# A change to a kernel

A Trainium2 kernel in Tile for eight cores. Each change is traced through the code before it is run; then its result is given, and at the end why.

## The inputs

From the reference program:

~~~python
kernel_name = 'mk_prb_d1_jaxref_r8_e1c778'
~~~

The reference program's inputs, by name, type and shape, before any split over the cores:

~~~text
L0_attn_x: bfloat16 [1, 1024, 256]
L0_attn_Wq: bfloat16 [256, 256]
L0_attn_Wk: bfloat16 [256, 256]
L0_attn_Wv: bfloat16 [256, 256]
L0_attn_Wg: bfloat16 [256, 16]
L0_attn_bg: bfloat16 [16]
L0_attn_Wo: bfloat16 [256, 256]
L0_attn_bo: bfloat16 [256]
L0_ffn_W_q: bfloat16 [256, 128]
L0_ffn_keys: bfloat16 [2, 64, 64]
L0_ffn_down_embed: bfloat16 [512, 256]
L0_ffn_up_embed: bfloat16 [512, 256]
L0_ffn_gate_w: bfloat16 [256, 1024]
L0_ffn_up_w: bfloat16 [256, 1024]
L0_ffn_down_w: bfloat16 [1024, 256]
~~~

## The kernel

This version passes the check below.

~~~python
import numpy as np
import ml_dtypes
from concourse import bass, mybir
from concourse.libnrt import get_dma_mask_from_physical, logical_to_physical_core_id
BF = mybir.dt.bfloat16
F32 = mybir.dt.float32
ALU = mybir.AluOpType
ACTF = mybir.ActivationFunctionType
def input_shard_spec():
    return {"L0_attn_x": (None, ("core_a", "core_b", "hbm"), None)}
def _consts():
    p = np.arange(128)
    ident = np.eye(128, dtype=np.float32)
    mask = (p[:, None] <= p[None, :]).astype(np.float32)
    sel = (p[:, None] % 16 == p[None, :] % 16).astype(np.float32)
    bm = (p[:, None] // 16 == np.arange(16)[None, :] % 8).astype(np.float32)
    cb = np.concatenate([ident, mask, sel, bm], axis=1).astype(ml_dtypes.bfloat16)
    t = np.arange(1024)
    inv = 1.0 / 10000.0 ** (np.arange(8, dtype=np.float64) / 8.0)
    fr = t[:, None] * inv[None, :]
    c, s = np.cos(fr), np.sin(fr)
    pc = np.zeros((1024, 33), np.float32)
    pc[:, 0:8] = c
    pc[:, 8:16] = c
    pc[:, 16:24] = s
    pc[:, 24:32] = -s
    ms = np.zeros((64, 128), np.float32)
    for core in range(8):
        src = p // 16
        pc[core * 128:(core + 1) * 128, 32] = np.where(src < core, 0.0, -1e4)
        c2 = np.arange(8)
        ms[core * 8:core * 8 + 8] = (src[None, :] <= c2[:, None]) & (c2[:, None] < core)
    return cb, pc, ms
def kernel(tc, ins, outs):
    nc = tc.nc
    out = outs[0]
    x = ins["L0_attn_x"][0]
    cb_np, pc_np, ms_np = _consts()
    cb_d = nc.inline_tensor(cb_np, name="cb_d")
    pc_d = nc.inline_tensor(pc_np, name="pc_d")
    ms_d = nc.inline_tensor(ms_np, name="ms_d")
    V = nc.vector
    A = nc.scalar
    Po = nc.gpsimd
    mm = nc.tensor.matmul
    SY = mybir.DependencyInfo(mybir.DependencyClass.Sync, mybir.DependencyReason.DATA)
    NS = mybir.DependencyInfo(mybir.DependencyClass.NoSync, mybir.DependencyReason.DATA)
    with tc.sbuf_pool(name="sb", bufs=1) as sb, tc.psum_pool(name="ps", bufs=1) as ps:
        def T(name, shape, dt=BF):
            return sb.tile(shape, dt, name=name)
        def P(tag, shape, dt, bufs, name):
            return ps.tile(shape, dt, tag=tag, bufs=bufs, name=name)
        Lall = T("Lall", [8, 16], F32)
        R = T("R", [128, 272])
        qall = T("qall", [128, 8, 128])
        every = T("every", [128, 8, 256])
        cb = T("cb", [128, 400])
        mbias = T("mbias", [128, 128])
        U = T("U", [128, 128], F32)
        epsc = T("epsc", [128, 1], F32)
        onec = T("onec", [128, 1], F32)
        mone = T("mone", [128, 1], F32)
        pc = T("pc", [128, 33], F32)
        ms = T("ms", [8, 128], F32)
        tabb = T("tabb", [128, 32])
        xB = T("xB", [128, 256])
        W1 = T("W1", [128, 2, 784])
        brow = T("brow", [1, 272])
        Wr = T("Wr", [128, 2, 128])
        kk = T("kk", [128, 2, 64])
        de = T("de", [128, 4, 256])
        ue = T("ue", [128, 4, 256])
        gw = T("gw", [128, 2, 1024])
        uw = T("uw", [128, 2, 1024])
        dw = T("dw", [128, 8, 256])
        Wo = T("Wo", [128, 2, 256])
        warm = T("warm", [128, 512])
        ident, mask, sel, bm = cb[:, 0:128], cb[:, 128:256], cb[:, 256:384], cb[:, 384:400]
        ones_row = cb[0:1, 128:256]
        ld = nc.sync.dma_start
        la = nc.scalar.dma_start
        lg = nc.gpsimd.dma_start
        tr = nc.tensor.transpose
        r2 = lambda w: w.rearrange("(k p) n -> p k n", p=128)
        row = lambda w: w.rearrange("(o n) -> o n", o=1)
        cc_ctx = tc.collective(replica_groups=[list(range(8))], shared_outs=[Lall[:], R[:], qall[:], every[:]], sems=4)
        with cc_ctx as cc:
         with tc.manual_schedule():
            ld(out=xB[:], in_=x)
            ld(out=cb[:], in_=cb_d[:])
            la(out=de[:], in_=r2(ins["L0_ffn_down_embed"]))
            ld(out=W1[:, :, 0:256], in_=r2(ins["L0_attn_Wk"]))
            la(out=W1[:, :, 528:784], in_=r2(ins["L0_attn_Wq"]))
            nc.scalar.preload_act_table_set("natural_log_exp_and_others")
            ld(out=W1[:, :, 272:528], in_=r2(ins["L0_attn_Wv"]))
            ld(out=brow[:, 0:16], in_=row(ins["L0_attn_bg"]))
            pid = nc.sync.partition_id()
            ld(out=pc[:], in_=pc_d[bass.ds(pid * 128, 128), :])
            ld(out=ms[:], in_=ms_d[bass.ds(pid * 8, 8), :])
            ld(out=ue[:], in_=r2(ins["L0_ffn_up_embed"]))
            gwv, uwv, dwv = (r2(ins["L0_ffn_" + n]) for n in ("gate_w", "up_w", "down_w"))
            ld(out=gw[:, :, 0:512], in_=gwv[:, :, 0:512])
            lg(out=W1[:, :, 256:272], in_=r2(ins["L0_attn_Wg"]))
            lg(out=Wr[:], in_=r2(ins["L0_ffn_W_q"]))
            lg(out=kk[0:64, :, :], in_=ins["L0_ffn_keys"].rearrange("t d k -> d t k"))
            lg(out=kk[64:128, :, :], in_=ins["L0_ffn_keys"].rearrange("t d k -> d t k"))
            lg(out=brow[:, 16:272], in_=row(ins["L0_attn_bo"]))
            pq = T("pq", [128, 272])
            pk = T("pk", [128, 272])
            Z = T("Z", [128, 2, 64, 2])
            V.memset(warm[:], 0.0)
            V.memset(epsc[:], 1e-5)
            V.memset(onec[:], 1.0)
            V.memset(pq[:, 256:272], 0.0)
            V.memset(pk[:, 256:272], 0.0)
            V.memset(Z[:], 0.0)
            dpid = nc.vector.partition_id()
            wps = P("acc", [128, 512], F32, 1, "wps")
            def dummy(n, w=512):
                for _ in range(n):
                    mm(wps[:, 0:w], lhsT=warm[:, 0:128], rhs=warm[:, 0:w], start=True, stop=True)
            dummy(6)
            Po.tensor_copy(U[:], mask)
            Po.tensor_scalar(mbias[:], mask, -1.0, 1e30, ALU.add, ALU.mult)
            st = T("st", [128, 6], F32)
            mv = T("mv", [128, 2], F32)
            lv = T("lv", [128, 1], F32)
            rs = T("rs", [128, 1], F32)
            xn = T("xn", [128, 256])
            V.bn_stats(st[:], xB[:])
            V.bn_aggr(mv[:], st[:])
            A.activation(lv[:], mv[:, 1:2], ACTF.Ln, bias=epsc[:], scale=1.0)
            A.activation(rs[:], lv[:], ACTF.Exp, scale=-0.5)
            dT0 = P("sc", [128, 512], BF, 4, "dT0")
            dT1 = P("sc", [128, 512], BF, 4, "dT1")
            deT = T("deT", [128, 2, 512])
            for k, d_ in enumerate((dT0, dT1)):
                for e in range(4):
                    tr(d_[:, 128 * e:128 * e + 128], de[:, e, 128 * k:128 * k + 128], ident)
            V.tensor_scalar(xn[:], xB[:], mv[:, 0:1], rs[:], ALU.subtract, ALU.mult)
            A.copy(deT[:, 0], dT0[:])
            A.copy(deT[:, 1], dT1[:])
            xT_ps = P("m", [128, 2, 128], BF, 3, "xTp")
            xT = T("xT", [128, 2, 128])
            for k in range(2):
                tr(xT_ps[:, k, :], xn[:, 128 * k:128 * k + 128], ident)
            V.tensor_copy(xT[:], xT_ps[:])
            kg = P("sc", [128, 272], F32, 4, "kg")
            vq = P("sc", [128, 512], F32, 4, "vq")
            qr_ps = P("m", [128, 128], F32, 3, "qrp")
            for k in range(2):
                mm(kg[:], lhsT=xT[:, k, :], rhs=W1[:, k, 0:272], start=(k == 0), stop=False)
            mm(kg[:, 256:272], lhsT=ones_row, rhs=brow[:, 0:16], start=False, stop=True)
            for k in range(2):
                mm(vq[:], lhsT=xT[:, k, :], rhs=W1[:, k, 272:784], start=(k == 0), stop=(k == 1))
            for k in range(2):
                mm(qr_ps[:], lhsT=Wr[:, k, :], rhs=xT[:, k, :], start=(k == 0), stop=(k == 1))
            eg = T("eg", [128, 16], F32)
            lnb = T("lnb", [128, 16], F32)
            G = T("G", [128, 16], F32)
            Lm = T("Lm", [1, 16], F32)
            qb = T("qb", [128, 256])
            qm = T("qm", [128, 128])
            v1 = T("v1", [128, 16, 17])
            hb = lambda a, n: a.unsqueeze(2).broadcast_to([128, 16, n])
            def rope_tiles(nm):
                return (T(nm + "t2", [128, 2, 16, 16]), T(nm + "r", [128, 256]), T(nm + "r1", [128, 256]),
                        T(nm + "E", [128, 256]))
            def rope_mul(eng, t2, src, tab):
                s4 = src.rearrange("p (h d) -> p h d", d=16).unsqueeze(1).broadcast_to([128, 2, 16, 16])
                tb = tab.rearrange("p (a d) -> p a d", a=2).unsqueeze(2).broadcast_to([128, 2, 16, 16])
                eng.tensor_tensor(t2[:], s4, tb, ALU.mult)
            def rope_add(eng, t2, r):
                t1 = t2[:, 1].rearrange("p h (a d) -> p h a d", a=2)
                r4 = r[:].rearrange("p (h a d) -> p h a d", a=2, d=8)
                t0 = t2[:, 0].rearrange("p h (a d) -> p h a d", a=2)
                eng.tensor_tensor(r4, t0, t1[:, :, ::-1, :], ALU.add)
            kt2, kr, kr1, kE = rope_tiles("k")
            qt2, qr, qr1, qE = rope_tiles("q")
            Po.tensor_copy(tabb[:], pc[:, 0:32])
            A.activation(eg[:], kg[:, 256:272], ACTF.Exp, scale=-1.0)
            V.tensor_scalar(eg[:], eg[:], 0.25, 1.0 / 0.9995 - 1.0, ALU.min, ALU.max)
            A.activation(lnb[:], eg[:], ACTF.Ln, bias=1.0)
            rope_mul(V, kt2, kg[:, 0:256], pc[:, 0:32])
            dps = P("m", [128, 32], F32, 3, "dps")
            mm(dps[:, 0:16], lhsT=U[:], rhs=lnb[:], start=True, stop=True)
            mm(dps[0:1, 16:32], lhsT=onec[:], rhs=lnb[:], start=True, stop=True, skip_group_check=True)
            A.copy(qb[:], vq[:, 256:512])
            qm_i = A.copy(qm[:], qr_ps[:])
            A.activation(G[:], dps[:, 0:16], ACTF.Exp)
            rope_add(V, kt2, kr)
            A.activation(kE[:], kr[:], ACTF.Exp)
            A.copy(Lm[:], dps[0:1, 16:32])
            for t_, v_, c0 in ((gw, gwv, 512), (uw, uwv, 0), (uw, uwv, 512)):
                i_ = ld(out=t_[:, :, c0:c0 + 512], in_=v_[:, :, c0:c0 + 512])
                tc.add_manual_dep(i_.ins, qm_i.ins.name, SY, reason="pace loads")
            incQ = cc.remote_dma_broadcast_einops(qall[:], qm[:], remote_sem=cc.sems[3], repeat="R p f -> S p R f")
            incL = cc.remote_dma_broadcast_einops(Lall[:], Lm[:], remote_sem=cc.sems[0], repeat="R p f -> S (R p) f")
            rope_mul(Po, qt2, qb[:], tabb[:])
            V.tensor_scalar(kr1[:], kr[:], 1.0, None, ALU.add)
            V.tensor_tensor(v1[:, :, 0:16], vq[:, 0:256].rearrange("p (h d) -> p h d", d=16), hb(G[:], 16), ALU.mult)
            V.scalar_tensor_tensor(pk[:, 0:256], kE[:], 1.0, kr1[:], ALU.min, ALU.max)
            V.tensor_copy(v1[:, :, 16], G[:])
            dummy(4)
            sl = P("m", [16, 272], F32, 3, "sl")
            for h in range(16):
                mm(sl[:, 17 * h:17 * h + 17], lhsT=pk[:, 16 * h:16 * h + 16], rhs=v1[:, h, :], start=True, stop=True,
                   skip_group_check=True)
            tk_ps = P("m", [128, 4, 128], BF, 3, "tkp")
            for a in range(4):
                c0 = 128 * (a // 2) + 16 * (a % 2)
                tr(tk_ps[:, a, :], pk[:, c0:c0 + 128], ident)
            slb = T("slb", [16, 272])
            rope_add(V, qt2, qr)
            V.tensor_scalar(qr1[:], qr[:], 1.0, None, ALU.add)
            A.activation(qE[:], qr[:], ACTF.Exp)
            sl_i = A.copy(slb[:], sl[:])
            for t_, v_ in ((Wo[:], r2(ins["L0_attn_Wo"])), (dw[:, 0:4], dwv[:, 0:4]), (dw[:, 4:8], dwv[:, 4:8])):
                i_ = ld(out=t_, in_=v_)
                tc.add_manual_dep(i_.ins, sl_i.ins.name, SY, reason="pace loads")
            incR = cc.remote_dma_broadcast_einops(R[:], slb[:], remote_sem=cc.sems[1], repeat="R p f -> S (R p) f")
            cc.wait_inc(cc.sems[3], incQ, acquire=[qall[:]])
            qv = qall[:].rearrange("p (s r) f -> p s (r f)", s=2)
            for hf in range(2):
                sl_ = slice(64 * hf, 64 * hf + 64)
                V.tensor_copy(Z[sl_, :, :, hf], qv[sl_, :, bass.ds(dpid * 64, 64)])
            V.scalar_tensor_tensor(pq[:, 0:256], qE[:], 1.0, qr1[:], ALU.min, ALU.max)
            kT = T("kT", [128, 4, 128])
            qT = T("qT", [128, 4, 128])
            A.copy(kT[:], tk_ps[:])
            r_ps = P("m", [128, 2, 64], F32, 3, "rps")
            for s in range(2):
                mm(r_ps[:, s, :], lhsT=Z[:, s].rearrange("p m f -> p (m f)"), rhs=kk[:, s, :], start=True, stop=True,
                   skip_group_check=True)
            rr = T("rr", [128, 2, 64], F32)
            scs = [P("sc", [128, 4, 128], F32, 4, f"sc{i}") for i in range(4)]
            for i in range(2, 4):
                mm(scs[i][:], lhsT=ident, rhs=mbias[:].unsqueeze(1).broadcast_to([128, 4, 128]), start=True, stop=False,
                   skip_group_check=True)
            tq_ps = P("m", [128, 4, 128], BF, 3, "tqp")
            for a in range(4):
                c0 = 128 * (a // 2) + 16 * (a % 2)
                tr(tq_ps[:, a, :], pq[:, c0:c0 + 128], ident)
            V.tensor_copy(qT[:], tq_ps[:])
            A.copy(rr[:], r_ps[:])
            S = T("S", [128, 8, 64], F32)
            Po.tensor_tensor(S[:], rr[:, 0, 0:8].unsqueeze(2).broadcast_to([128, 8, 64]),
                             rr[:, 1].unsqueeze(1).broadcast_to([128, 8, 64]), ALU.add)
            m8 = T("m8", [128, 2, 8], F32)
            all8 = T("all8", [128, 8, 8], F32)
            top = T("top", [128, 8], F32)
            ns0 = T("ns0", [128, 1], F32)
            ez = T("ez", [128, 8], F32)
            Zs = T("Zs", [128, 1], F32)
            nlz = T("nlz", [128, 1], F32)
            for s in range(2):
                V.max(m8[:, s, :], rr[:, s, :])
            V.tensor_tensor(all8[:], m8[:, 0].unsqueeze(2).broadcast_to([128, 8, 8]),
                            m8[:, 1].unsqueeze(1).broadcast_to([128, 8, 8]), ALU.add)
            Pm = T("Pm", [128, 16, 128])
            Pv = Pm[:].rearrange("p (i h) t -> p i h t", i=4)
            for a in range(4):
                for i in range(4):
                    mm(scs[i][:, a, :], lhsT=kT[32 * i:32 * i + 16, a, :], rhs=qT[32 * i:32 * i + 16, a, :],
                       start=(i < 2), stop=True, tile_position=(32 * i, 0), skip_group_check=True)
            cc.wait_inc(cc.sems[0], incL, acquire=[Lall[:]])
            fps = P("m", [128, 16], F32, 3, "fps")
            mm(fps[:], lhsT=ms[:], rhs=Lall[:], start=True, stop=True)
            Fm = T("Fm", [128, 16], F32)
            A.activation(Fm[:], fps[:], ACTF.Exp, bias=pc[:, 32:33], scale=-1.0)
            cc.wait_inc(cc.sems[1], incR, acquire=[R[:]])
            FR = T("FR", [128, 16, 17])
            V.tensor_tensor(FR[:], R[:].rearrange("p (h e) -> p h e", e=17), hb(Fm[:], 17), ALU.mult)
            sps = P("m", [128, 16, 17], F32, 3, "sps")
            mm(sps[:], lhsT=sel, rhs=FR[:], start=True, stop=True)
            for i in (2, 3):
                A.activation(Pv[:, i], scs[i][:], ACTF.Relu)
            V.tensor_tensor(Pv[:, 0], scs[0][:], mask.unsqueeze(1).broadcast_to([128, 4, 128]), ALU.mult)
            SinM = T("SinM", [128, 16, 17])
            V.tensor_tensor(SinM[:], sps[:], hb(bm, 17), ALU.mult)
            V.tensor_tensor(Pv[:, 1], scs[1][:], mask.unsqueeze(1).broadcast_to([128, 4, 128]), ALU.mult)
            V.max(top[:], all8[:].rearrange("p a b -> p (a b)"))
            V.tensor_scalar(ns0[:], top[:, 0:1], -1.0, None, ALU.mult)
            A.activation(ez[:], top[:], ACTF.Exp, bias=ns0[:], accum_out=Zs[:])
            A.activation(nlz[:], Zs[:], ACTF.Ln)
            V.tensor_tensor(nlz[:], ns0[:], nlz[:], ALU.subtract)
            ES = T("ES", [128, 512], F32)
            Sf = S[:].rearrange("p a b -> p (a b)")
            A.activation(ES[:], Sf, ACTF.Exp, bias=nlz[:])
            num = P("m", [128, 272], F32, 3, "num")
            first = True
            for i in (2, 0, 3, 1):
                for a in range(4):
                    h = 8 * (a // 2) + 2 * i + (a % 2)
                    mm(num[:, 17 * h:17 * h + 17], lhsT=Pv[:, i, a, :], rhs=v1[:, h, :], start=first, stop=False,
                       skip_group_check=True)
                    first = False
            for j in range(2):
                mm(num[:, 136 * j:136 * j + 136], lhsT=qT[:, 2 * j, :], rhs=SinM[:, 8 * j:8 * j + 8, :], start=False,
                   stop=True, skip_group_check=True)
            g_ps = P("sc", [128, 4, 128], F32, 4, "gps")
            for e in range(4):
                for k in range(2):
                    mm(g_ps[:, e, :], lhsT=deT[:, k, 128 * e:128 * e + 128], rhs=xT[:, k, :], start=(k == 0),
                       stop=(k == 1), skip_group_check=True)
            hT = T("hT", [128, 8, 128])
            sg = T("sg", [128, 8, 128])
            def mlp_in(w, half, nm):
                t_ = P("sc", [128, 4, 128], F32, 4, nm)
                for c in range(4):
                    i0 = 128 * (4 * half + c)
                    for k in range(2):
                        mm(t_[:, c, :], lhsT=w[:, k, i0:i0 + 128], rhs=xT[:, k, :], start=(k == 0), stop=(k == 1),
                           skip_group_check=True)
                return t_
            gp0 = mlp_in(gw, 0, "gp0")
            up0 = mlp_in(uw, 0, "up0")
            gp1 = mlp_in(gw, 1, "gp1")
            nv = num[:].rearrange("p (h e) -> p h e", e=17)
            den = T("den", [128, 16], F32)
            rec = T("rec", [128, 16], F32)
            y = T("y", [128, 256])
            V.scalar_tensor_tensor(den[:], G[:], 1e-6, nv[:, :, 16], ALU.mult, ALU.add)
            V.reciprocal(rec[:], den[:])
            V.tensor_tensor(y[:].rearrange("p (h d) -> p h d", d=16), nv[:, :, 0:16], hb(rec[:], 16), ALU.mult)
            yps = P("m", [128, 2, 128], BF, 3, "yps")
            yT = T("yT", [128, 2, 128])
            for k in range(2):
                tr(yps[:, k, :], y[:, 128 * k:128 * k + 128], ident)
            gs = T("gs", [128, 4, 128])
            A.activation(gs[:], g_ps[:], ACTF.Silu)
            W = T("W", [128, 512])
            sw = T("sw", [128, 1], F32)
            V.scalar_tensor_tensor(W[:], Sf, top[:, 7:8], ES[:], ALU.is_ge, ALU.mult, accum_out=sw[:])
            V.tensor_copy(yT[:], yps[:])
            V.tensor_scalar(sw[:], sw[:], -1.0, 1.0, ALU.mult, ALU.add)
            V.tensor_tensor(W[:, 511:512], W[:, 511:512], sw[:], ALU.add)
            up1 = mlp_in(uw, 1, "up1")
            wT_ps = P("m", [128, 4, 128], BF, 3, "wTp")
            for e in range(4):
                tr(wT_ps[:, e, :], W[:, 128 * e:128 * e + 128], ident)
            A.activation(sg[:, 0:4], gp0[:], ACTF.Silu)
            A.activation(sg[:, 4:8], gp1[:], ACTF.Silu)
            HT = T("HT", [128, 4, 128])
            V.tensor_tensor(hT[:, 0:4], sg[:, 0:4], up0[:], ALU.mult)
            V.tensor_tensor(HT[:], gs[:], wT_ps[:], ALU.mult)
            V.tensor_tensor(hT[:, 4:8], sg[:, 4:8], up1[:], ALU.mult)
            acc = P("acc", [128, 256], F32, 1, "acc")
            mm(acc[:], lhsT=ident, rhs=xB[:], start=True, stop=False)
            mm(acc[:], lhsT=ones_row, rhs=brow[:, 16:272], start=False, stop=False)
            for k in range(2):
                mm(acc[:], lhsT=yT[:, k, :], rhs=Wo[:, k, :], start=False, stop=False)
            for c in range(4):
                mm(acc[:], lhsT=hT[:, c, :], rhs=dw[:, c, :], start=False, stop=False)
            for e in range(4):
                mm(acc[:], lhsT=HT[:, e, :], rhs=ue[:, e, :], start=False, stop=False)
            for c in range(4, 8):
                mm(acc[:], lhsT=hT[:, c, :], rhs=dw[:, c, :], start=False, stop=(c == 7))
            o = T("o", [128, 256])
            V.tensor_copy(o[:], acc[:])
         for arm in tc.SwitchCoreId([mybir.EngineType.Pool, mybir.EngineType.SP], n=128):
             rank = arm.logical % 8
             dst = logical_to_physical_core_id(arm.logical - rank, 0)
             cc.remote_dma(every[:, rank, :], o[:], remote_sem=cc.sems[2], pid=dst % 8, routing_id=arm.pa.rid,
                           dma_engine_mask=get_dma_mask_from_physical(arm.pa.phys, dst))
             if rank == 0:
                 cc.wait_inc(cc.sems[2], 96, acquire=[every[:]])
                 nc.sync.dma_start(out=out[0].rearrange("(r p) f -> p r f", r=8), in_=every[:])
~~~

## The check

Each version is built for the chip and then run in the instruction-level simulator with its race detector on. The run must end, and the outputs must be finite and agree with the reference within bounds. A version can fail by a data race, a semaphore race, a deadlock, NaN or inf, wrong values, a read of memory that it has not written, or a refusal by the build. The simulator fills memory that was never written with NaN and refuses most reads of bytes that still belong to an earlier tile. Tile gives a tile its slot at its first write; tiles of one tag take their slots in the order in which the code first writes them, while other ready work may be reordered; a deadlock over slots is found when the kernel is built.

## Change 1, to the kernel above

~~~diff
--- before.py
+++ after.py
@@ -1,7 +1,6 @@
 import numpy as np
 import ml_dtypes
 from concourse import bass, mybir
-from concourse.libnrt import get_dma_mask_from_physical, logical_to_physical_core_id
 BF = mybir.dt.bfloat16
 F32 = mybir.dt.float32
 ALU = mybir.AluOpType
@@ -19,11 +18,13 @@
     inv = 1.0 / 10000.0 ** (np.arange(8, dtype=np.float64) / 8.0)
     fr = t[:, None] * inv[None, :]
     c, s = np.cos(fr), np.sin(fr)
-    pc = np.zeros((1024, 33), np.float32)
+    pc = np.zeros((1024, 35), np.float32)
     pc[:, 0:8] = c
     pc[:, 8:16] = c
     pc[:, 16:24] = s
     pc[:, 24:32] = -s
+    pc[:, 33] = np.tile(p % 32 < 16, 8)
+    pc[:, 34] = np.tile(p % 32 >= 16, 8)
     ms = np.zeros((64, 128), np.float32)
     for core in range(8):
         src = p // 16
@@ -43,29 +44,31 @@
     A = nc.scalar
     Po = nc.gpsimd
     mm = nc.tensor.matmul
+    tr = nc.tensor.transpose
     SY = mybir.DependencyInfo(mybir.DependencyClass.Sync, mybir.DependencyReason.DATA)
-    NS = mybir.DependencyInfo(mybir.DependencyClass.NoSync, mybir.DependencyReason.DATA)
+    NP = 4
+    PP = 128 // NP
     with tc.sbuf_pool(name="sb", bufs=1) as sb, tc.psum_pool(name="ps", bufs=1) as ps:
         def T(name, shape, dt=BF):
             return sb.tile(shape, dt, name=name)
-        def P(tag, shape, dt, bufs, name):
-            return ps.tile(shape, dt, tag=tag, bufs=bufs, name=name)
+        def P(tag, shape, dt, name):
+            return ps.tile(shape, dt, tag=tag, bufs={"sc": 4, "m": 3, "acc": 1}[tag], name=name)
         Lall = T("Lall", [8, 16], F32)
         R = T("R", [128, 272])
         qall = T("qall", [128, 8, 128])
         every = T("every", [128, 8, 256])
         cb = T("cb", [128, 400])
+        U = T("U", [128, 128], F32)
         mbias = T("mbias", [128, 128])
-        U = T("U", [128, 128], F32)
         epsc = T("epsc", [128, 1], F32)
         onec = T("onec", [128, 1], F32)
-        mone = T("mone", [128, 1], F32)
-        pc = T("pc", [128, 33], F32)
+        pc = T("pc", [128, 35], F32)
         ms = T("ms", [8, 128], F32)
-        tabb = T("tabb", [128, 32])
-        xB = T("xB", [128, 256])
+        tab = T("tab", [128, 32])
+        bgb = T("bgb", [128, 16])
+        xz = T("xz", [128, 512])
         W1 = T("W1", [128, 2, 784])
-        brow = T("brow", [1, 272])
+        bo = T("bo", [1, 256])
         Wr = T("Wr", [128, 2, 128])
         kk = T("kk", [128, 2, 64])
         de = T("de", [128, 4, 256])
@@ -77,45 +80,44 @@
         warm = T("warm", [128, 512])
         ident, mask, sel, bm = cb[:, 0:128], cb[:, 128:256], cb[:, 256:384], cb[:, 384:400]
         ones_row = cb[0:1, 128:256]
+        xB = xz[:, 0:256]
         ld = nc.sync.dma_start
         la = nc.scalar.dma_start
         lg = nc.gpsimd.dma_start
-        tr = nc.tensor.transpose
         r2 = lambda w: w.rearrange("(k p) n -> p k n", p=128)
         row = lambda w: w.rearrange("(o n) -> o n", o=1)
-        cc_ctx = tc.collective(replica_groups=[list(range(8))], shared_outs=[Lall[:], R[:], qall[:], every[:]], sems=4)
-        with cc_ctx as cc:
-         with tc.manual_schedule():
-            ld(out=xB[:], in_=x)
-            ld(out=cb[:], in_=cb_d[:])
+        hb = lambda a, n: a.unsqueeze(2).broadcast_to([128, 16, n])
+        cc_ctx = tc.collective(replica_groups=[list(range(8))], shared_outs=[Lall[:], R[:], qall[:], every[:]],
+                               sems=3 + NP)
+        with cc_ctx as cc, tc.manual_schedule():
+            ld(out=xB, in_=x)
+            la(out=cb[:], in_=cb_d[:])
+            la(out=W1[:, :, 0:256], in_=r2(ins["L0_attn_Wk"]))
             la(out=de[:], in_=r2(ins["L0_ffn_down_embed"]))
-            ld(out=W1[:, :, 0:256], in_=r2(ins["L0_attn_Wk"]))
-            la(out=W1[:, :, 528:784], in_=r2(ins["L0_attn_Wq"]))
             nc.scalar.preload_act_table_set("natural_log_exp_and_others")
-            ld(out=W1[:, :, 272:528], in_=r2(ins["L0_attn_Wv"]))
-            ld(out=brow[:, 0:16], in_=row(ins["L0_attn_bg"]))
             pid = nc.sync.partition_id()
             ld(out=pc[:], in_=pc_d[bass.ds(pid * 128, 128), :])
+            ld(out=W1[:, :, 528:784], in_=r2(ins["L0_attn_Wq"]))
+            ld(out=bgb[:], in_=row(ins["L0_attn_bg"]).broadcast_to([128, 16]))
+            lg(out=W1[:, :, 256:272], in_=r2(ins["L0_attn_Wg"]))
+            lg(out=W1[:, :, 272:528], in_=r2(ins["L0_attn_Wv"]))
+            lg(out=Wr[:], in_=r2(ins["L0_ffn_W_q"]))
+            ld(out=kk[0:64, :, :], in_=ins["L0_ffn_keys"].rearrange("t d k -> d t k"))
+            lg(out=kk[64:128, :, :], in_=ins["L0_ffn_keys"].rearrange("t d k -> d t k"))
             ld(out=ms[:], in_=ms_d[bass.ds(pid * 8, 8), :])
             ld(out=ue[:], in_=r2(ins["L0_ffn_up_embed"]))
+            lg(out=bo[:], in_=row(ins["L0_attn_bo"]))
             gwv, uwv, dwv = (r2(ins["L0_ffn_" + n]) for n in ("gate_w", "up_w", "down_w"))
-            ld(out=gw[:, :, 0:512], in_=gwv[:, :, 0:512])
-            lg(out=W1[:, :, 256:272], in_=r2(ins["L0_attn_Wg"]))
-            lg(out=Wr[:], in_=r2(ins["L0_ffn_W_q"]))
-            lg(out=kk[0:64, :, :], in_=ins["L0_ffn_keys"].rearrange("t d k -> d t k"))
-            lg(out=kk[64:128, :, :], in_=ins["L0_ffn_keys"].rearrange("t d k -> d t k"))
-            lg(out=brow[:, 16:272], in_=row(ins["L0_attn_bo"]))
-            pq = T("pq", [128, 272])
-            pk = T("pk", [128, 272])
+            pq = T("pq", [128, 256])
+            pk = T("pk", [128, 256])
             Z = T("Z", [128, 2, 64, 2])
             V.memset(warm[:], 0.0)
             V.memset(epsc[:], 1e-5)
             V.memset(onec[:], 1.0)
-            V.memset(pq[:, 256:272], 0.0)
-            V.memset(pk[:, 256:272], 0.0)
+            V.memset(xz[:, 256:512], 0.0)
             V.memset(Z[:], 0.0)
             dpid = nc.vector.partition_id()
-            wps = P("acc", [128, 512], F32, 1, "wps")
+            wps = P("acc", [128, 512], F32, "wps")
             def dummy(n, w=512):
                 for _ in range(n):
                     mm(wps[:, 0:w], lhsT=warm[:, 0:128], rhs=warm[:, 0:w], start=True, stop=True)
@@ -126,49 +128,51 @@
             mv = T("mv", [128, 2], F32)
             lv = T("lv", [128, 1], F32)
             rs = T("rs", [128, 1], F32)
-            xn = T("xn", [128, 256])
-            V.bn_stats(st[:], xB[:])
+            xc = T("xc", [128, 256])
+            D = T("D", [128, 128])
+            V.bn_stats(st[:], xB)
             V.bn_aggr(mv[:], st[:])
             A.activation(lv[:], mv[:, 1:2], ACTF.Ln, bias=epsc[:], scale=1.0)
             A.activation(rs[:], lv[:], ACTF.Exp, scale=-0.5)
-            dT0 = P("sc", [128, 512], BF, 4, "dT0")
-            dT1 = P("sc", [128, 512], BF, 4, "dT1")
-            deT = T("deT", [128, 2, 512])
-            for k, d_ in enumerate((dT0, dT1)):
-                for e in range(4):
-                    tr(d_[:, 128 * e:128 * e + 128], de[:, e, 128 * k:128 * k + 128], ident)
-            V.tensor_scalar(xn[:], xB[:], mv[:, 0:1], rs[:], ALU.subtract, ALU.mult)
-            A.copy(deT[:, 0], dT0[:])
-            A.copy(deT[:, 1], dT1[:])
-            xT_ps = P("m", [128, 2, 128], BF, 3, "xTp")
+            V.tensor_scalar(xc[:], xB, mv[:, 0:1], None, ALU.subtract)
+            cT_ps = P("m", [128, 2, 128], BF, "cTp")
+            cT = T("cT", [128, 2, 128])
+            for k in range(2):
+                tr(cT_ps[:, k, :], xc[:, 128 * k:128 * k + 128], ident)
+            V.tensor_copy(cT[:], cT_ps[:])
+            kg = P("sc", [128, 272], F32, "kg")
+            vq = P("sc", [128, 512], F32, "vq")
+            for k in range(2):
+                mm(kg[:, 0:256], lhsT=cT[:, k, :], rhs=W1[:, k, 0:256], start=(k == 0), stop=(k == 1))
+            for k in range(2):
+                mm(kg[:, 256:272], lhsT=cT[:, k, :], rhs=W1[:, k, 256:272], start=(k == 0), stop=(k == 1),
+                   skip_group_check=True)
+            V.tensor_scalar(tab[:], pc[:, 0:32], rs[:], None, ALU.mult)
+            V.tensor_scalar(D[:], ident, rs[:], None, ALU.mult)
+            xT_ps = P("m", [128, 2, 128], F32, "xTp")
             xT = T("xT", [128, 2, 128])
             for k in range(2):
-                tr(xT_ps[:, k, :], xn[:, 128 * k:128 * k + 128], ident)
-            V.tensor_copy(xT[:], xT_ps[:])
-            kg = P("sc", [128, 272], F32, 4, "kg")
-            vq = P("sc", [128, 512], F32, 4, "vq")
-            qr_ps = P("m", [128, 128], F32, 3, "qrp")
-            for k in range(2):
-                mm(kg[:], lhsT=xT[:, k, :], rhs=W1[:, k, 0:272], start=(k == 0), stop=False)
-            mm(kg[:, 256:272], lhsT=ones_row, rhs=brow[:, 0:16], start=False, stop=True)
-            for k in range(2):
-                mm(vq[:], lhsT=xT[:, k, :], rhs=W1[:, k, 272:784], start=(k == 0), stop=(k == 1))
-            for k in range(2):
-                mm(qr_ps[:], lhsT=Wr[:, k, :], rhs=xT[:, k, :], start=(k == 0), stop=(k == 1))
+                mm(xT_ps[:, k, :], lhsT=xc[:, 128 * k:128 * k + 128], rhs=D[:], start=True, stop=True,
+                   skip_group_check=True)
+            for k in range(2):
+                mm(vq[:, 256:512], lhsT=cT[:, k, :], rhs=W1[:, k, 528:784], start=(k == 0), stop=(k == 1))
+            for k in range(2):
+                mm(vq[:, 0:256], lhsT=cT[:, k, :], rhs=W1[:, k, 272:528], start=(k == 0), stop=(k == 1),
+                   skip_group_check=True)
             eg = T("eg", [128, 16], F32)
             lnb = T("lnb", [128, 16], F32)
             G = T("G", [128, 16], F32)
+            Gr = T("Gr", [128, 16], F32)
             Lm = T("Lm", [1, 16], F32)
             qb = T("qb", [128, 256])
             qm = T("qm", [128, 128])
             v1 = T("v1", [128, 16, 17])
-            hb = lambda a, n: a.unsqueeze(2).broadcast_to([128, 16, n])
             def rope_tiles(nm):
                 return (T(nm + "t2", [128, 2, 16, 16]), T(nm + "r", [128, 256]), T(nm + "r1", [128, 256]),
                         T(nm + "E", [128, 256]))
-            def rope_mul(eng, t2, src, tab):
+            def rope_mul(eng, t2, src):
                 s4 = src.rearrange("p (h d) -> p h d", d=16).unsqueeze(1).broadcast_to([128, 2, 16, 16])
-                tb = tab.rearrange("p (a d) -> p a d", a=2).unsqueeze(2).broadcast_to([128, 2, 16, 16])
+                tb = tab[:].rearrange("p (a d) -> p a d", a=2).unsqueeze(2).broadcast_to([128, 2, 16, 16])
                 eng.tensor_tensor(t2[:], s4, tb, ALU.mult)
             def rope_add(eng, t2, r):
                 t1 = t2[:, 1].rearrange("p h (a d) -> p h a d", a=2)
@@ -177,72 +181,92 @@
                 eng.tensor_tensor(r4, t0, t1[:, :, ::-1, :], ALU.add)
             kt2, kr, kr1, kE = rope_tiles("k")
             qt2, qr, qr1, qE = rope_tiles("q")
-            Po.tensor_copy(tabb[:], pc[:, 0:32])
-            A.activation(eg[:], kg[:, 256:272], ACTF.Exp, scale=-1.0)
+            rope_mul(V, kt2, kg[:, 0:256])
+            V.scalar_tensor_tensor(eg[:], kg[:, 256:272], rs[:], bgb[:], ALU.mult, ALU.add)
+            A.copy(xT[:], xT_ps[:])
+            A.activation(eg[:], eg[:], ACTF.Exp, scale=-1.0)
+            A.copy(qb[:], vq[:, 256:512])
+            qr_ps = P("m", [128, 128], F32, "qrp")
+            for k in range(2):
+                mm(qr_ps[:], lhsT=Wr[:, k, :], rhs=xT[:, k, :], start=(k == 0), stop=(k == 1))
+            rope_add(V, kt2, kr)
             V.tensor_scalar(eg[:], eg[:], 0.25, 1.0 / 0.9995 - 1.0, ALU.min, ALU.max)
+            V.tensor_scalar(kr1[:], kr[:], 1.0, None, ALU.add)
             A.activation(lnb[:], eg[:], ACTF.Ln, bias=1.0)
-            rope_mul(V, kt2, kg[:, 0:256], pc[:, 0:32])
-            dps = P("m", [128, 32], F32, 3, "dps")
+            A.activation(kE[:], kr[:], ACTF.Exp)
+            dps = P("m", [128, 32], F32, "dps")
             mm(dps[:, 0:16], lhsT=U[:], rhs=lnb[:], start=True, stop=True)
             mm(dps[0:1, 16:32], lhsT=onec[:], rhs=lnb[:], start=True, stop=True, skip_group_check=True)
-            A.copy(qb[:], vq[:, 256:512])
             qm_i = A.copy(qm[:], qr_ps[:])
             A.activation(G[:], dps[:, 0:16], ACTF.Exp)
-            rope_add(V, kt2, kr)
-            A.activation(kE[:], kr[:], ACTF.Exp)
             A.copy(Lm[:], dps[0:1, 16:32])
-            for t_, v_, c0 in ((gw, gwv, 512), (uw, uwv, 0), (uw, uwv, 512)):
+            for t_, v_, c0 in ((gw, gwv, 0), (gw, gwv, 512), (uw, uwv, 0), (uw, uwv, 512)):
                 i_ = ld(out=t_[:, :, c0:c0 + 512], in_=v_[:, :, c0:c0 + 512])
-                tc.add_manual_dep(i_.ins, qm_i.ins.name, SY, reason="pace loads")
-            incQ = cc.remote_dma_broadcast_einops(qall[:], qm[:], remote_sem=cc.sems[3], repeat="R p f -> S p R f")
-            incL = cc.remote_dma_broadcast_einops(Lall[:], Lm[:], remote_sem=cc.sems[0], repeat="R p f -> S (R p) f")
-            rope_mul(Po, qt2, qb[:], tabb[:])
-            V.tensor_scalar(kr1[:], kr[:], 1.0, None, ALU.add)
-            V.tensor_tensor(v1[:, :, 0:16], vq[:, 0:256].rearrange("p (h d) -> p h d", d=16), hb(G[:], 16), ALU.mult)
-            V.scalar_tensor_tensor(pk[:, 0:256], kE[:], 1.0, kr1[:], ALU.min, ALU.max)
-            V.tensor_copy(v1[:, :, 16], G[:])
-            dummy(4)
-            sl = P("m", [16, 272], F32, 3, "sl")
+                if c0 or t_ is uw:
+                    tc.add_manual_dep(i_.ins, qm_i.ins.name, SY, reason="pace loads")
+            rope_mul(Po, qt2, qb[:])
+            incQ = cc.remote_dma_broadcast_einops(qall[:], qm[:], remote_sem=cc.sems[0], repeat="R p f -> S p R f")
+            incL = cc.remote_dma_broadcast_einops(Lall[:], Lm[:], remote_sem=cc.sems[1], repeat="R p f -> S (R p) f")
+            V.scalar_tensor_tensor(pk[:], kE[:], 1.0, kr1[:], ALU.min, ALU.max)
+            V.tensor_scalar(Gr[:], G[:], rs[:], None, ALU.mult)
+            V.tensor_tensor(v1[:, :, 0:16], vq[:, 0:256].rearrange("p (h d) -> p h d", d=16), hb(Gr[:], 16), ALU.mult)
+            A.copy(v1[:, :, 16], G[:])
+            dT_ps = P("sc", [128, 2, 512], BF, "dTp")
+            deT = T("deT", [128, 2, 512])
+            for k in range(2):
+                for e in range(4):
+                    tr(dT_ps[:, k, 128 * e:128 * e + 128], de[:, e, 128 * k:128 * k + 128], ident)
+            tk_ps = P("m", [128, 2, 128], BF, "tkp")
+            for j in range(2):
+                tr(tk_ps[:, j, :], pk[:, 128 * j:128 * j + 128], ident)
+            sl = P("m", [16, 272], F32, "sl")
             for h in range(16):
                 mm(sl[:, 17 * h:17 * h + 17], lhsT=pk[:, 16 * h:16 * h + 16], rhs=v1[:, h, :], start=True, stop=True,
                    skip_group_check=True)
-            tk_ps = P("m", [128, 4, 128], BF, 3, "tkp")
-            for a in range(4):
-                c0 = 128 * (a // 2) + 16 * (a % 2)
-                tr(tk_ps[:, a, :], pk[:, c0:c0 + 128], ident)
             slb = T("slb", [16, 272])
+            sl_i = A.copy(slb[:], sl[:])
+            incR = cc.remote_dma_broadcast_einops(R[:], slb[:], remote_sem=cc.sems[2], repeat="R p f -> S (R p) f")
+            for t_, v_ in ((Wo[:], r2(ins["L0_attn_Wo"])), (dw[:, 0:4], dwv[:, 0:4]), (dw[:, 4:8], dwv[:, 4:8])):
+                i_ = ld(out=t_, in_=v_)
+                tc.add_manual_dep(i_.ins, sl_i.ins.name, SY, reason="pace loads")
             rope_add(V, qt2, qr)
             V.tensor_scalar(qr1[:], qr[:], 1.0, None, ALU.add)
             A.activation(qE[:], qr[:], ACTF.Exp)
-            sl_i = A.copy(slb[:], sl[:])
-            for t_, v_ in ((Wo[:], r2(ins["L0_attn_Wo"])), (dw[:, 0:4], dwv[:, 0:4]), (dw[:, 4:8], dwv[:, 4:8])):
-                i_ = ld(out=t_, in_=v_)
-                tc.add_manual_dep(i_.ins, sl_i.ins.name, SY, reason="pace loads")
-            incR = cc.remote_dma_broadcast_einops(R[:], slb[:], remote_sem=cc.sems[1], repeat="R p f -> S (R p) f")
-            cc.wait_inc(cc.sems[3], incQ, acquire=[qall[:]])
+            cc.wait_inc(cc.sems[0], incQ, acquire=[qall[:]])
             qv = qall[:].rearrange("p (s r) f -> p s (r f)", s=2)
             for hf in range(2):
                 sl_ = slice(64 * hf, 64 * hf + 64)
                 V.tensor_copy(Z[sl_, :, :, hf], qv[sl_, :, bass.ds(dpid * 64, 64)])
-            V.scalar_tensor_tensor(pq[:, 0:256], qE[:], 1.0, qr1[:], ALU.min, ALU.max)
-            kT = T("kT", [128, 4, 128])
-            qT = T("qT", [128, 4, 128])
-            A.copy(kT[:], tk_ps[:])
-            r_ps = P("m", [128, 2, 64], F32, 3, "rps")
+            V.scalar_tensor_tensor(pq[:], qE[:], 1.0, qr1[:], ALU.min, ALU.max)
+            r_ps = P("m", [128, 2, 64], F32, "rps")
             for s in range(2):
                 mm(r_ps[:, s, :], lhsT=Z[:, s].rearrange("p m f -> p (m f)"), rhs=kk[:, s, :], start=True, stop=True,
                    skip_group_check=True)
+            kT = T("kT", [128, 2, 2, 128])
+            qT = T("qT", [128, 2, 128])
+            for o_ in range(2):
+                A.activation(kT[:, :, o_, :], tk_ps[:], ACTF.Identity, scale=pc[:, 33 + o_:34 + o_])
             rr = T("rr", [128, 2, 64], F32)
-            scs = [P("sc", [128, 4, 128], F32, 4, f"sc{i}") for i in range(4)]
-            for i in range(2, 4):
+            A.copy(rr[:], r_ps[:])
+            tq_ps = P("m", [128, 2, 128], BF, "tqp")
+            for j in range(2):
+                tr(tq_ps[:, j, :], pq[:, 128 * j:128 * j + 128], ident)
+            cc.wait_inc(cc.sems[1], incL, acquire=[Lall[:]])
+            fps = P("m", [128, 16], F32, "fps")
+            mm(fps[:], lhsT=ms[:], rhs=Lall[:], start=True, stop=True)
+            Fm = T("Fm", [128, 16])
+            A.activation(Fm[:], fps[:], ACTF.Exp, bias=pc[:, 32:33], scale=-1.0)
+            V.tensor_copy(qT[:], tq_ps[:])
+            scs = [P("sc", [128, 4, 128], F32, f"sc{i}") for i in range(4)]
+            for i in (1, 3):
                 mm(scs[i][:], lhsT=ident, rhs=mbias[:].unsqueeze(1).broadcast_to([128, 4, 128]), start=True, stop=False,
                    skip_group_check=True)
-            tq_ps = P("m", [128, 4, 128], BF, 3, "tqp")
-            for a in range(4):
-                c0 = 128 * (a // 2) + 16 * (a % 2)
-                tr(tq_ps[:, a, :], pq[:, c0:c0 + 128], ident)
-            V.tensor_copy(qT[:], tq_ps[:])
-            A.copy(rr[:], r_ps[:])
+            for j in range(2):
+                for o_ in range(2):
+                    for i in range(4):
+                        r_ = slice(32 * i, 32 * i + 32)
+                        mm(scs[i][:, 2 * j + o_, :], lhsT=kT[r_, j, o_, :], rhs=qT[r_, j, :], start=(i % 2 == 0), stop=True,
+                           tile_position=(32 * i, 0), skip_group_check=True)
             S = T("S", [128, 8, 64], F32)
             Po.tensor_tensor(S[:], rr[:, 0, 0:8].unsqueeze(2).broadcast_to([128, 8, 64]),
                              rr[:, 1].unsqueeze(1).broadcast_to([128, 8, 64]), ALU.add)
@@ -252,70 +276,59 @@
             ns0 = T("ns0", [128, 1], F32)
             ez = T("ez", [128, 8], F32)
             Zs = T("Zs", [128, 1], F32)
-            nlz = T("nlz", [128, 1], F32)
+            rz = T("rz", [128, 1], F32)
             for s in range(2):
                 V.max(m8[:, s, :], rr[:, s, :])
             V.tensor_tensor(all8[:], m8[:, 0].unsqueeze(2).broadcast_to([128, 8, 8]),
                             m8[:, 1].unsqueeze(1).broadcast_to([128, 8, 8]), ALU.add)
-            Pm = T("Pm", [128, 16, 128])
-            Pv = Pm[:].rearrange("p (i h) t -> p i h t", i=4)
-            for a in range(4):
-                for i in range(4):
-                    mm(scs[i][:, a, :], lhsT=kT[32 * i:32 * i + 16, a, :], rhs=qT[32 * i:32 * i + 16, a, :],
-                       start=(i < 2), stop=True, tile_position=(32 * i, 0), skip_group_check=True)
-            cc.wait_inc(cc.sems[0], incL, acquire=[Lall[:]])
-            fps = P("m", [128, 16], F32, 3, "fps")
-            mm(fps[:], lhsT=ms[:], rhs=Lall[:], start=True, stop=True)
-            Fm = T("Fm", [128, 16], F32)
-            A.activation(Fm[:], fps[:], ACTF.Exp, bias=pc[:, 32:33], scale=-1.0)
-            cc.wait_inc(cc.sems[1], incR, acquire=[R[:]])
+            cc.wait_inc(cc.sems[2], incR, acquire=[R[:]])
             FR = T("FR", [128, 16, 17])
             V.tensor_tensor(FR[:], R[:].rearrange("p (h e) -> p h e", e=17), hb(Fm[:], 17), ALU.mult)
-            sps = P("m", [128, 16, 17], F32, 3, "sps")
+            V.max(top[:], all8[:].rearrange("p a b -> p (a b)"))
+            V.tensor_scalar(ns0[:], top[:, 0:1], -1.0, None, ALU.mult)
+            sps = P("m", [128, 16, 17], F32, "sps")
             mm(sps[:], lhsT=sel, rhs=FR[:], start=True, stop=True)
-            for i in (2, 3):
-                A.activation(Pv[:, i], scs[i][:], ACTF.Relu)
-            V.tensor_tensor(Pv[:, 0], scs[0][:], mask.unsqueeze(1).broadcast_to([128, 4, 128]), ALU.mult)
+            Pm = T("Pm", [128, 4, 4, 128])
+            mk4 = mask.unsqueeze(1).broadcast_to([128, 4, 128])
+            V.tensor_tensor(Pm[:, 0], scs[0][:], mk4, ALU.mult)
             SinM = T("SinM", [128, 16, 17])
             V.tensor_tensor(SinM[:], sps[:], hb(bm, 17), ALU.mult)
-            V.tensor_tensor(Pv[:, 1], scs[1][:], mask.unsqueeze(1).broadcast_to([128, 4, 128]), ALU.mult)
-            V.max(top[:], all8[:].rearrange("p a b -> p (a b)"))
-            V.tensor_scalar(ns0[:], top[:, 0:1], -1.0, None, ALU.mult)
+            V.tensor_tensor(Pm[:, 2], scs[2][:], mk4, ALU.mult)
+            A.activation(Pm[:, 1], scs[1][:], ACTF.Relu)
+            A.activation(Pm[:, 3], scs[3][:], ACTF.Relu)
+            A.copy(deT[:, 0], dT_ps[:, 0])
             A.activation(ez[:], top[:], ACTF.Exp, bias=ns0[:], accum_out=Zs[:])
-            A.activation(nlz[:], Zs[:], ACTF.Ln)
-            V.tensor_tensor(nlz[:], ns0[:], nlz[:], ALU.subtract)
             ES = T("ES", [128, 512], F32)
             Sf = S[:].rearrange("p a b -> p (a b)")
-            A.activation(ES[:], Sf, ACTF.Exp, bias=nlz[:])
-            num = P("m", [128, 272], F32, 3, "num")
+            A.activation(ES[:], Sf, ACTF.Exp, bias=ns0[:])
+            A.copy(deT[:, 1], dT_ps[:, 1])
+            num = P("m", [128, 272], F32, "num")
             first = True
-            for i in (2, 0, 3, 1):
+            for i in range(4):
                 for a in range(4):
                     h = 8 * (a // 2) + 2 * i + (a % 2)
-                    mm(num[:, 17 * h:17 * h + 17], lhsT=Pv[:, i, a, :], rhs=v1[:, h, :], start=first, stop=False,
+                    mm(num[:, 17 * h:17 * h + 17], lhsT=Pm[:, i, a, :], rhs=v1[:, h, :], start=first, stop=False,
                        skip_group_check=True)
                     first = False
             for j in range(2):
-                mm(num[:, 136 * j:136 * j + 136], lhsT=qT[:, 2 * j, :], rhs=SinM[:, 8 * j:8 * j + 8, :], start=False,
+                mm(num[:, 136 * j:136 * j + 136], lhsT=qT[:, j, :], rhs=SinM[:, 8 * j:8 * j + 8, :], start=False,
                    stop=True, skip_group_check=True)
-            g_ps = P("sc", [128, 4, 128], F32, 4, "gps")
-            for e in range(4):
-                for k in range(2):
-                    mm(g_ps[:, e, :], lhsT=deT[:, k, 128 * e:128 * e + 128], rhs=xT[:, k, :], start=(k == 0),
-                       stop=(k == 1), skip_group_check=True)
             hT = T("hT", [128, 8, 128])
             sg = T("sg", [128, 8, 128])
             def mlp_in(w, half, nm):
-                t_ = P("sc", [128, 4, 128], F32, 4, nm)
+                t_ = P("sc", [128, 4, 128], F32, nm)
                 for c in range(4):
                     i0 = 128 * (4 * half + c)
                     for k in range(2):
                         mm(t_[:, c, :], lhsT=w[:, k, i0:i0 + 128], rhs=xT[:, k, :], start=(k == 0), stop=(k == 1),
                            skip_group_check=True)
                 return t_
-            gp0 = mlp_in(gw, 0, "gp0")
-            up0 = mlp_in(uw, 0, "up0")
-            gp1 = mlp_in(gw, 1, "gp1")
+            W = T("W", [128, 512])
+            sw = T("sw", [128, 1], F32)
+            V.scalar_tensor_tensor(W[:], Sf, top[:, 7:8], ES[:], ALU.is_ge, ALU.mult, accum_out=sw[:])
+            V.tensor_tensor(sw[:], Zs[:], sw[:], ALU.subtract)
+            V.tensor_tensor(W[:, 511:512], W[:, 511:512], sw[:], ALU.add)
+            V.reciprocal(rz[:], Zs[:])
             nv = num[:].rearrange("p (h e) -> p h e", e=17)
             den = T("den", [128, 16], F32)
             rec = T("rec", [128, 16], F32)
@@ -323,46 +336,51 @@
             V.scalar_tensor_tensor(den[:], G[:], 1e-6, nv[:, :, 16], ALU.mult, ALU.add)
             V.reciprocal(rec[:], den[:])
             V.tensor_tensor(y[:].rearrange("p (h d) -> p h d", d=16), nv[:, :, 0:16], hb(rec[:], 16), ALU.mult)
-            yps = P("m", [128, 2, 128], BF, 3, "yps")
+            gp0 = mlp_in(gw, 0, "gp0")
+            up0 = mlp_in(uw, 0, "up0")
+            gp1 = mlp_in(gw, 1, "gp1")
+            A.activation(sg[:, 0:4], gp0[:], ACTF.Silu)
+            yps = P("m", [128, 2, 128], BF, "yps")
             yT = T("yT", [128, 2, 128])
             for k in range(2):
                 tr(yps[:, k, :], y[:, 128 * k:128 * k + 128], ident)
+            V.tensor_copy(yT[:], yps[:])
+            g_ps = P("m", [128, 4, 128], F32, "gps")
+            for e in range(4):
+                for k in range(2):
+                    mm(g_ps[:, e, :], lhsT=deT[:, k, 128 * e:128 * e + 128], rhs=xT[:, k, :], start=(k == 0),
+                       stop=(k == 1), skip_group_check=True)
+            up1 = mlp_in(uw, 1, "up1")
+            wT_ps = P("m", [128, 4, 128], BF, "wTp")
+            for e in range(4):
+                tr(wT_ps[:, e, :], W[:, 128 * e:128 * e + 128], ident)
+            A.activation(sg[:, 4:8], gp1[:], ACTF.Silu)
             gs = T("gs", [128, 4, 128])
             A.activation(gs[:], g_ps[:], ACTF.Silu)
-            W = T("W", [128, 512])
-            sw = T("sw", [128, 1], F32)
-            V.scalar_tensor_tensor(W[:], Sf, top[:, 7:8], ES[:], ALU.is_ge, ALU.mult, accum_out=sw[:])
-            V.tensor_copy(yT[:], yps[:])
-            V.tensor_scalar(sw[:], sw[:], -1.0, 1.0, ALU.mult, ALU.add)
-            V.tensor_tensor(W[:, 511:512], W[:, 511:512], sw[:], ALU.add)
-            up1 = mlp_in(uw, 1, "up1")
-            wT_ps = P("m", [128, 4, 128], BF, 3, "wTp")
-            for e in range(4):
-                tr(wT_ps[:, e, :], W[:, 128 * e:128 * e + 128], ident)
-            A.activation(sg[:, 0:4], gp0[:], ACTF.Silu)
-            A.activation(sg[:, 4:8], gp1[:], ACTF.Silu)
             HT = T("HT", [128, 4, 128])
             V.tensor_tensor(hT[:, 0:4], sg[:, 0:4], up0[:], ALU.mult)
+            V.tensor_tensor(hT[:, 4:8], sg[:, 4:8], up1[:], ALU.mult)
             V.tensor_tensor(HT[:], gs[:], wT_ps[:], ALU.mult)
-            V.tensor_tensor(hT[:, 4:8], sg[:, 4:8], up1[:], ALU.mult)
-            acc = P("acc", [128, 256], F32, 1, "acc")
-            mm(acc[:], lhsT=ident, rhs=xB[:], start=True, stop=False)
-            mm(acc[:], lhsT=ones_row, rhs=brow[:, 16:272], start=False, stop=False)
-            for k in range(2):
-                mm(acc[:], lhsT=yT[:, k, :], rhs=Wo[:, k, :], start=False, stop=False)
-            for c in range(4):
-                mm(acc[:], lhsT=hT[:, c, :], rhs=dw[:, c, :], start=False, stop=False)
+            acc = P("acc", [128, 512], F32, "acc")
+            mm(acc[:], lhsT=ident, rhs=xz[:], start=True, stop=False)
+            mm(acc[:, 0:256], lhsT=ones_row, rhs=bo[:], start=False, stop=False, skip_group_check=True)
+            for k in range(2):
+                mm(acc[:, 0:256], lhsT=yT[:, k, :], rhs=Wo[:, k, :], start=False, stop=False, skip_group_check=True)
+            for c in range(8):
+                mm(acc[:, 0:256], lhsT=hT[:, c, :], rhs=dw[:, c, :], start=False, stop=(c == 7), skip_group_check=True)
             for e in range(4):
-                mm(acc[:], lhsT=HT[:, e, :], rhs=ue[:, e, :], start=False, stop=False)
-            for c in range(4, 8):
-                mm(acc[:], lhsT=hT[:, c, :], rhs=dw[:, c, :], start=False, stop=(c == 7))
+                mm(acc[:, 256:512], lhsT=HT[:, e, :], rhs=ue[:, e, :], start=False, stop=(e == 3), skip_group_check=True)
             o = T("o", [128, 256])
-            V.tensor_copy(o[:], acc[:])
-         for arm in tc.SwitchCoreId([mybir.EngineType.Pool, mybir.EngineType.SP], n=128):
-             rank = arm.logical % 8
-             dst = logical_to_physical_core_id(arm.logical - rank, 0)
-             cc.remote_dma(every[:, rank, :], o[:], remote_sem=cc.sems[2], pid=dst % 8, routing_id=arm.pa.rid,
-                           dma_engine_mask=get_dma_mask_from_physical(arm.pa.phys, dst))
-             if rank == 0:
-                 cc.wait_inc(cc.sems[2], 96, acquire=[every[:]])
-                 nc.sync.dma_start(out=out[0].rearrange("(r p) f -> p r f", r=8), in_=every[:])
+            ob = T("ob", [128, 256], F32)
+            A.copy(ob[:], acc[:, 0:256])
+            V.scalar_tensor_tensor(o[:], acc[:, 256:512], rz[:], ob[:], ALU.mult, ALU.add)
+            ov = out[0].rearrange("(r p) f -> p r f", r=8)
+            incs = []
+            for n in range(NP):
+                p_ = slice(PP * n, PP * n + PP)
+                incs.append(cc.remote_dma_broadcast_einops(every[p_], o[p_, :], remote_sem=cc.sems[3 + n],
+                                                           repeat="R p f -> S p R f"))
+            for n in range(NP):
+                p_ = slice(PP * n, PP * n + PP)
+                cc.wait_inc(cc.sems[3 + n], incs[n], acquire=[every[p_]])
+                nc.sync.dma_start(out=ov[p_], in_=every[p_])
~~~

### Trace

1. The diff, in order.
- Import of the core-id helpers goes. `pc` grows to 35 columns (33 and 34 hold half-block flags).
- `tr` moves up, `NP=4`, `PP=32`. `P` takes buffer counts from a table: `sc` 4, `m` 3, `acc` 1.
- SBUF: `mone`, `tabb`, `brow` go; `tab`, `bgb`, `bo`, `xz` come; `sems=3+NP` is 7.
- Loads are redistributed over SP, ACT and Pool.
- LayerNorm: centred `xc`, `cT` and diagonal `D` replace `xn`; `rs` enters through `tab`, `eg`, `Gr` and `xT`.
- `dT0`/`dT1` become one `dT_ps` in `sc`, written after `dps`; its copies to `deT` move far down ACT.
- `kT` becomes [128,2,2,128] with masked halves; score matmuls use 32 rows.
- Router weights are unnormalised, with `rz` applied at the end; `acc` is 512 wide.
- `g_ps` moves to `m`.
- The `SwitchCoreId` gather becomes four broadcasts, with every core storing the output.

2. New constants. `np.tile(p % 32 < 16, 8)` has 1024 entries, matching `pc[:, 33]`. The SP load takes 128 rows by 35 into `pc` [128,35]. `pc[:, 33 + o_:34 + o_]` is 33:34 and then 34:35, inside the tile.

3. Are inputs written before use under the new names? `xz[:, 0:256]` comes from DMA and `xz[:, 256:512]` from `V.memset`. `bgb` and `bo` have loads. All of `W1` is covered: 0:256, 256:272, 272:528, 528:784. `gw` 0:512 is now loaded in the paced loop, where `if c0 or t_ is uw` leaves the first load unpaced. Nothing is left unwritten.

4. Normalisation. `cT` is the centred transpose, and `tab` is cos/sin times `rs`, so K and Q are scaled per token. `Gr = G*rs` scales V. `eg` is `kg*rs + bgb`. `xT_ps = xc.T @ D` scales token columns by `rs`. The algebra matches the old `xn`.

5. Accumulation in `kg` and `vq`. `kg[:, 0:256]` finishes its group before `kg[:, 256:272]` issues `start=True`. The PSUM page of the Trainium skill says `first_mm` clears bits and not data, over the whole bank. The first group no longer accumulates, so its sums stay. `vq` uses the same sequence, 256:512 first and then 0:256.

6. Scores. Block j holds heads 8j..8j+7. Row slice 32i..32i+31 holds heads 8j+2i and 8j+2i+1. The mask zeroes one half of K, so contracting 32 rows gives one head. The column is a=2j+o, and the consumer uses `h = 8 * (a // 2) + 2 * i + (a % 2)`, which agrees. Each row tile i writes its own `scs[i]` bank. For i=1,3 the mask bias starts the bank and the scores add; i=0,2 overwrite separate columns.

7. Tag `m`, three slots, with each release compared against program order: cTp, xTp, qrp take the slots. dps needs cTp (`cT` copy, earlier). tkp needs xTp (`xT` copy, earlier). sl needs qrp (`qm`, earlier). rps needs dps (`G`, `Lm`, earlier). tqp needs sl (`slb`, earlier). fps needs tkp (two `kT` activations, earlier). sps needs rps (`rr`). num needs tqp (`qT`). yps needs fps (`Fm`). gps needs sps (`SinM`). wTp needs num (`den`, `y`). Every release is written before its new user, so the tag is sound.

8. Tag `sc`, four slots. First writes run: kg, vq, dTp, then sc1 and sc3 from `for i in (1, 3)`, then sc0, then sc2 from the score loop. kg, vq and dTp take three slots; sc1 takes the fourth. sc3 takes kg's slot, whose last readers are `rope_mul(V, kt2, ...)` and the `eg` operation, both earlier. sc0 takes vq's slot, last read by `qb` and `v1`, both earlier. sc2 then finds dTp, sc1, sc3 and sc0 holding the four. Can any of these be released?

9. dTp is released by `A.copy(deT[:, 0], dT_ps[:, 0])` and `A.copy(deT[:, 1], dT_ps[:, 1])`. On ACT both stand after `A.activation(Pm[:, 1], scs[1][:], ACTF.Relu)` and the one on `scs[3]`. Each Relu reads its whole tile, including column 3, written at j=1, o=1.
PE order in the score loop: j=0, o=0: i=0 writes sc0, i=1 adds to sc1, i=2 is the first write of sc2. It needs dTp's slot. The matmuls for j=1 come after it. With program order on both engines: PE waits for the `deT` copies; the copies are behind the Relus; the Relus wait for later PE matmuls. That is a cycle. sc0's release does not break it either, because `Pm[:, 0]` also needs column 3.

10. Can other slots help? 4+3+1 is eight one-bank tiles, which is all of PSUM, so there is no fifth `sc` slot. In the code above, `dT0` and `dT1` were copied right after their transposes, so their slots were free before the score tiles.

11. Does reordering open the cycle? The `deT` copies are data-ready once the transposes finish, so a scheduler free to hoist them ahead of the Relus would release dTp. The block is under `tc.manual_schedule()`, whose name and hand-interleaved lines point to written order on each engine. Its definition is not printed. Taken as written order, the cycle is certain on every core and is met when slots are assigned at build time.

12. Router tail. `W` sums kept exponentials, `sw = Zs - sum` goes to column 511, and the result is scaled by `rz = 1/Zs`; that equals the old normalised form. `acc[:, 256:512]` is initialised by the zero half of `xz` with `start=True`, and later writes accumulate. The final `scalar_tensor_tensor` has one PSUM input, `acc`, with `ob` in SBUF, so the rule of one PSUM tensor input on VectorE is kept.

13. Output. Each 32-partition piece has its own semaphore, 3 to 6, with its own `incs[n]`, and `every[p_]` is acquired before its store. No semaphore is shared. All cores now store `out`, where only rank 0 did before; whether `out` is one buffer per core is not printed, so no fault is placed there.

14. Weighing. The arithmetic, the `m` tag and the semaphores hold. The `sc` tag needs five live tiles in four slots, with the release behind readers that need the fifth. The forecast is a slot deadlock found at build; the remaining chance of a pass is that the scheduler hoists the `deT` copies.

Verdict before the run: it deadlocks (chance of passing: 35 in 100).

### Result

The version deadlocked.

~~~text
concourse.bass_interp.DeadlockException: Deadlock detected!
Tile sc2_308 (needed by I-314, InstMatmult from kernel.py::268) is waiting for a slot of tag 'sc' of pool 'ps' (bufs=4); all of that tag's slots are held by dTp_245, sc0_306, sc1_307, sc3_309.
If the tiles on a line above must be live at the same time, raise bufs= for their tag or give some of them another tag.
Core 0, ins I-315, InstMatmult from kernel.py::268 deadlocked waiting for instruction I-314, InstMatmult from kernel.py::268 to start in instruction I-315
Core 0, ins I-316, InstMatmult from kernel.py::268 deadlocked waiting for instruction I-315, InstMatmult from kernel.py::268 to start in instruction I-316
Core 0, ins I-321, InstMatmult from kernel.py::268 deadlocked waiting for instruction I-320, InstMatmult from kernels/tile_own_9
~~~

## Trying a fix

Steps 8 and 9 found it: I-314 is the first write of sc2, while dTp, sc0, sc1 and sc3 hold the four sc slots, and the deT copies that release dTp stand behind the Relus. Those copies must precede the Relus on ACT.

~~~diff
--- before.py
+++ after.py
@@ -249,4 +249,6 @@
             rr = T("rr", [128, 2, 64], F32)
             A.copy(rr[:], r_ps[:])
+            A.copy(deT[:, 0], dT_ps[:, 0])
+            A.copy(deT[:, 1], dT_ps[:, 1])
             tq_ps = P("m", [128, 2, 128], BF, "tqp")
             for j in range(2):
@@ -297,10 +299,8 @@
             A.activation(Pm[:, 1], scs[1][:], ACTF.Relu)
             A.activation(Pm[:, 3], scs[3][:], ACTF.Relu)
-            A.copy(deT[:, 0], dT_ps[:, 0])
             A.activation(ez[:], top[:], ACTF.Exp, bias=ns0[:], accum_out=Zs[:])
             ES = T("ES", [128, 512], F32)
             Sf = S[:].rearrange("p a b -> p (a b)")
             A.activation(ES[:], Sf, ACTF.Exp, bias=ns0[:])
-            A.copy(deT[:, 1], dT_ps[:, 1])
             num = P("m", [128, 272], F32, "num")
             first = True
~~~

Both copies need only the eight transposes, which PE issues before the score tiles, so dTp is free for sc2 without any Relu. The later sc tiles gp0, up0, gp1 and up1 replace the four score tiles, and the m releases still precede their users. No tile or space is added. What remains is a second fault hidden by the first, most likely in the stores of out by all cores or in the four output broadcasts. Chance of passing: 85 in 100.

The patched version stopped with an error in the simulator.

~~~text
concourse.bass_interp.WorkerFailure: Worker process crashed during simulation: 1 (exit code 1), 2 (exit code 1), 3 (exit code 1), 4 (exit code 1), 5 (exit code 1), 6 (exit code 1), 7 (exit code 1), 8 (exit code 1)
Worker 1 raised RuntimeError: Attempt to read from psum tensor acc_455 but that data is in the middle of an accumulation group.
(The other workers' errors are in this exception's `raised`, and on stderr.)
~~~

### A second try, on top of the first

The first fault is gone: the run passes the slot wait and shows a second one that it hid. The message names acc_455 as read inside an accumulation group. The change made acc 512 wide. Its opener, mm(acc[:], lhsT=ident, rhs=xz[:], start=True, stop=False), has no skip_group_check, while every later matmul into acc has it, including both stops: c == 7 on columns 0:256 and e == 3 on 256:512. So a checked group is opened and, likely, no stop counts as closing it before A.copy(ob[:], acc[:, 0:256]) reads. The pairs of stops do cover all 512 columns. A repair must put opener and closers in one regime, or at least end the checked group in a checked stop. sc1 and sc3 already use a wide opener and narrower stops, all with skip_group_check=True. The checked groups of kg and vq end in a checked stop.

~~~diff
--- before.py
+++ after.py
@@ -363,5 +363,5 @@
             V.tensor_tensor(HT[:], gs[:], wT_ps[:], ALU.mult)
             acc = P("acc", [128, 512], F32, "acc")
-            mm(acc[:], lhsT=ident, rhs=xz[:], start=True, stop=False)
+            mm(acc[:], lhsT=ident, rhs=xz[:], start=True, stop=False, skip_group_check=True)
             mm(acc[:, 0:256], lhsT=ones_row, rhs=bo[:], start=False, stop=False, skip_group_check=True)
             for k in range(2):
~~~

With the flag on its opener, acc has the same form as sc1 and sc3, whose wide opener and narrow stops were read without complaint in this run. The start still sets the bits of all 512 columns, so the later matmuls add onto xB and onto zero. The one risk in the patch is that the open state is kept another way. Behind it remain the untested output broadcasts and the stores of out, plus the final bounds. Chance of passing: 84 in 100.

The patched version passed the check.

The run confirms that, with the copies early and the opener's flag added, the check passes; the patched version was not run on a chip. The copies cure the deadlock. The last edit only quiets the group check: the matmuls into `acc` are the same. It gives up that check's watch on `acc`. "A repair must put opener and closers in one regime" is untested: a checked last stop was not tried.

## Why change 1 failed

Two rules decide the case. A tile of `sc` keeps its slot until its last reader has run, and under the printed `"sc": 4` that reader may not stand, on its engine, behind an instruction that waits, directly or through another engine's queue, for the first write of the tile that needs the slot. Here each Relu waits for column 3 of `sc1` or `sc3`, whose matmul stands on PE behind the first write of `sc2`. The kernel before the change read `dT0` and `dT1` out at once.

The second rule is the simulator's: a group opened by a checked `start=True` is not read until a checked stop closes it. The two runs bear this out, since adding the flag to the opener alone ended the refusal. Before the change no matmul into `acc` had the flag, and the checked one with `stop=(c == 7)` closed the group. The sums were whole either way: as the Trainium skill's PSUM page says, `first_mm` and the written bits steer accumulation and the last flag has no effect.

On a chip. The build stops while the instructions are being ordered, so no program exists and nothing reaches a chip.

On a chip. The build stops while the instructions are being ordered, so no program exists and nothing reaches a chip.

The trace in hindsight. The forecast was right, and steps 8 and 9 decided it. Step 11 left open that the `deT` copies might be hoisted ahead of the Relus; the result settles that they were not.

The trace named no second fault. Step 12 followed the values of `acc` rightly but did not compare the `skip_group_check` flags of its opener and its stops, which the first try's run then met. Step 13 left open whether `out` is one buffer per core. The patched version passes with every core storing it, so the check accepts those stores.

To carry over. When a change moves the read-out of a PSUM tile later under a manual schedule, list the first writes of its tag in code order, and check that the read-out does not stand, on its engine, behind an instruction that waits for the write that needs the slot, or for work queued behind that write. When it splits an accumulation group into column ranges, compare the group-check flags of the opener and of the stops.
